# A change to a kernel

A Trainium2 kernel in Tile for eight cores. Each change is traced through the code before it is run; then its result is given, and at the end why.

## The inputs

From the reference program:

~~~python
kernel_name = 'mk_macaron_d1_jaxref_r4_24a286'
~~~

The reference program's inputs, by name, type and shape, before any split over the cores:

~~~text
L0_attn_x: bfloat16 [2, 2048, 256]
L0_attn_Wq: bfloat16 [256, 256]
L0_attn_bq: bfloat16 [256]
L0_attn_Wk: bfloat16 [256, 256]
L0_attn_bk: bfloat16 [256]
L0_attn_Wv: bfloat16 [256, 256]
L0_attn_bv: bfloat16 [256]
L0_attn_Wo: bfloat16 [256, 256]
L0_attn_bo: bfloat16 [256]
L0_ffn_gate_w: bfloat16 [16, 256]
L0_ffn_Wg: bfloat16 [16, 512, 256]
L0_ffn_Wu: bfloat16 [16, 512, 256]
L0_ffn_Wd: bfloat16 [16, 256, 512]
L0_ffn_Ws_g: bfloat16 [512, 256]
L0_ffn_Ws_u: bfloat16 [512, 256]
L0_ffn_Ws_d: bfloat16 [256, 512]
~~~

## The kernel

This version passes the check below. Parts that the changes do not touch are left out, as marked.

~~~python
import numpy as np
import ml_dtypes
import concourse.bass as bass
from concourse import mybir
from concourse.libnrt import (
    PhysicalAddress,
    get_dma_mask_from_physical,
    logical_to_physical_core_id,
)
from concourse.kernels.custom_comms.operand import DstId, remote_transfer
BF = mybir.dt.bfloat16
F32 = mybir.dt.float32
I32 = mybir.dt.int32
U32 = mybir.dt.uint32
U16 = mybir.dt.uint16
I16 = mybir.dt.int16
F16 = mybir.dt.float16
A = mybir.AluOpType
ACTF = mybir.ActivationFunctionType
AX = mybir.AxisListType
PSUM = bass.MemoryType.PSUM
P = 128
NT = 16
D = 256
FF = 512
T = 16
STEPS = (2048, 128, 8, 1, 16)
EPS = 1e-5
G4 = ("core_b", "hbm")
SAFE = 64.0
def input_shard_spec():
    return {
        "L0_attn_x": ("core_a", None, None),
        "L0_attn_Wq": (G4, None),
        "L0_attn_Wk": (G4, None),
        "L0_attn_Wv": (G4, None),
        "L0_attn_bq": (G4,),
        "L0_attn_bk": (G4,),
        "L0_ffn_Wg": (G4, None, None),
        "L0_ffn_Wu": (G4, None, None),
        "L0_ffn_Wd": (G4, None, None),
    }
def _consts():
# ... lines 44 to 50 left out
    f["iota16"] = np.tile(np.arange(16, dtype=np.float32), (P, 1))
# ... lines 52 to 97 left out
    tok = np.tile(np.arange(16)[None, :] * P + p[:, None], (1, 4))
    row, exp = np.arange(P) // 4, np.arange(P) % 4
    same = (exp[:, None] == exp[None, 0:64]).astype(np.float32)
# ... lines 101 to 104 left out
def _pack(d, np_dt):
    off, cols, c = {}, [], 0
    for k, v in d.items():
        off[k] = (c, v.shape[1])
        cols.append(v)
        c += v.shape[1]
    return off, np.concatenate(cols, 1).astype(np_dt), c
NODE = 128
NOSYNC = mybir.DependencyInfo(mybir.DependencyClass.NoSync, mybir.DependencyReason.SCHED_ONLY)
SYNC = mybir.DependencyInfo(mybir.DependencyClass.Sync, mybir.DependencyReason.DATA)
def _phys(lg, node_id):
    return logical_to_physical_core_id(lg, node_id, trn_type="TRN2")
def exchange(tc, sends, outs, expect, after=(), to=None):
# ... lines 118 to 120 left out
    ) as cc:
        same = [_phys(l, 0) for l in range(NODE)] == [_phys(l, 1) for l in range(NODE)]
        for arm in tc.SwitchCoreId([mybir.EngineType.Pool], n=NODE if same else 4 * NODE):
# ... lines 124 to 127 left out
            for i, piece in enumerate(sends(me)):
# ... lines 129 to 147 left out
                if trs:
                    sent = cc.remote_dma_fused(trs)
                    for d in after:
                        tc.add_manual_dep(sent.ins, d.name, SYNC, reason="sends what these accumulate")
# ... lines 152 to 159 left out
def kernel(tc, ins, outs):
    nc = tc.nc
    V, S, G, PE, SP = nc.vector, nc.scalar, nc.gpsimd, nc.tensor, nc.sync
# ... lines 163 to 179 left out
    with es:
        cst = es.enter_context(tc.tile_pool(name="cst", bufs=1))
        pers = es.enter_context(tc.tile_pool(name="pers", bufs=1))
        x_sb = pers.tile([P, NT, D], BF, name="x_sb", tag="rec")
        xv = x.rearrange("(j p) d -> p j d", p=P)
        idb = cst.tile([P, P], BF, name="idb")
        SP.dma_start(out=idb[:], in_=idram[:])
        g_sb = cst.tile([16, D], BF, name="g_sb")
# ... lines 188 to 192 left out
        cb = cst.tile([P, bn], BF, name="cb")
        cf = cst.tile([P, fn], F32, name="cf")
        x_own = pers.tile([P, 4, D], BF, name="x_own")
# ... lines 196 to 199 left out
        ch = cst.tile([P, hn], F16, name="ch")
        def F(k):
            o, n = foff[k]
            return cf[:, o : o + n]
        def B(k):
            o, n = boff[k]
            return cb[:, o : o + n]
        def H(k):
            o, n = hoff[k]
            return ch[:, o : o + n]
        ident = idb[:]
        iox = cst.tile([P, 2, 16, 32], I16, name="iox")
        thr16 = cst.tile([P, len(STEPS), T, 4], I16, name="thr16")
        mhalf = cst.tile([P, 4], F32, name="mhalf")
        G.memset(mhalf[:], -0.5)
        ones = cst.tile([P, P], BF, name="ones")
        V.memset(ones[:], 1.0)
        zero512 = cst.tile([P, 512], BF, name="zero512")
        V.memset(zero512[:], 0.0)
        rank_read = cst.tile([P, 1], BF, name="rank_read")
        V.tensor_copy(out=rank_read[:], in_=ones[:, bass.ds(own_v, 1)])
        wT = es.enter_context(tc.tile_pool(name="wT", bufs=1))
        sm = es.enter_context(tc.tile_pool(name="sm", bufs=2))
        work = es.enter_context(tc.tile_pool(name="work", bufs=2))
        wes = contextlib.ExitStack()
        wst = wes.enter_context(tc.tile_pool(name="wst", bufs=2))
        for o_, i_ in ((cf, fdram), (ch, hdram), (cb, bdram)):
            SP.dma_start(out=o_[:], in_=i_[:])
        def load(eng, out, in_):
            d = eng.dma_start(out=out, in_=in_)
            tc.add_manual_dep(d.ins, xload.name, SYNC, reason="the token rows come first")
        wgT = wT.tile([P, 4, 2, FF], BF, name="wgT")
        wuT = wT.tile([P, 4, 2, FF], BF, name="wuT")
        wdT = wT.tile([P, 4, 4, D], BF, name="wdT")
        wsgT = wT.tile([P, 2, FF], BF, name="wsgT")
        wsuT = wT.tile([P, 2, FF], BF, name="wsuT")
        wsdT = wT.tile([P, 4, D], BF, name="wsdT")
        def load_t(out, in_):
            d = SP.dma_start_transpose(out=out, in_=in_)
            tc.add_manual_dep(d.ins, xload.name, SYNC, reason="the token rows come first")
# ... lines 240 to 246 left out
        tab = [nc.dram_tensor(f"tab{i}", [2048, 264], U16) for i in range(2)]
        accd = [nc.dram_tensor(f"accd{i}", [2048, D], BF) for i in range(2)]
        zero = cst.tile([P, D], BF, name="zero")
        G.memset(zero[:], 0.0)
        wqkT = wT.tile([P, 2, 2, P], BF, name="wqkT")
        wvT = wT.tile([P, 2, 64], BF, name="wvT")
        woT = wT.tile([P, 4, D + 32], BF, name="woT")
        bqk_pad = wT.tile([P, 2], F32, name="bqk_pad")
        btot = wT.tile([1, D + 32], BF, name="btot")
        gT = wT.tile([P, 2, 16], BF, name="gT")
        gTf = wT.tile([P, 2, 16], F32, name="gTf")
        gs = wT.tile([P, 16], F32, name="gs")
        def chain(after, inst):
            if after is not None:
                tc.add_manual_dep(inst.ins, after.name, NOSYNC, reason="the engine takes the work in this order")
            return inst.ins
        def ln_stats(src, n):
            st = sm.tile([P, n, 6], F32, name=f"st{n}")
            mv = sm.tile([P, n, 2], F32, name=f"mv{n}")
            sd = sm.tile([P, n], F32, name=f"sd{n}")
            r = sm.tile([P, n], F32, name=f"rstd{n}")
            q = 4 if n == NT else 2
            for j in range(n):
                V.bn_stats(out=st[:, j], in_=src[:, j])
                stats_done = V.bn_aggr(out=mv[:, j], in_=st[:, j]).ins
                if j % q == q - 1:
                    c = slice(j + 1 - q, j + 1)
                    i_ = G.tensor_scalar(out=sd[:, c], in0=mv[:, c, 1], scalar1=EPS, scalar2=None, op0=A.add)
                    if j >= q:
                        tc.add_manual_dep(i_.ins, powed.name, NOSYNC, reason="one after the other")
                    powed = G.tensor_tensor(out=r[:, c], in0=sd[:, c], in1=mhalf[:, 0:q], op=A.pow).ins
            return mv, r, stats_done, powed
        def neg_mean(mv, r, n, after):
            nm = sm.tile([P, n], F32, name=f"nm{n}")
            chain(after, V.scalar_tensor_tensor(out=nm[:], in0=mv[:, :, 0], scalar=-1.0, in1=r[:], op0=A.mult, op1=A.mult))
            return nm
        def warm(ps, n, after, **kw):
            t = ps.tile([P, 3, 512] if kw["tag"] == "S" else [P, 1, 512], F32, name="warm", **kw)[:, 0]
            for _ in range(n):
                after = chain(after, PE.matmul(t, ones[:], zero512[:], start=True, stop=True, skip_group_check=True))
            return after
        def transpose_w2(ps, src, dst, eng, after=None):
            t = ps.tile([P, 2, FF], BF, tag="tr", bufs=2, name="trt")
            for kd in range(2):
                for f in range(4):
                    after = chain(after, PE.transpose(t[:, kd, f * P : f * P + P], src[:, f, kd * P : kd * P + P], ident))
            eng(dst, t[:])
            return after
        def transpose_wd(ps, src, dst, eng, after=None):
            t = ps.tile([P, 4, D], BF, tag="tr", bufs=2, name="trt")
            for f in range(4):
                for kd in range(2):
                    after = chain(after, PE.transpose(t[:, f, kd * P : kd * P + P], src[:, kd, f * P : f * P + P], ident))
            eng(dst, t[:])
            return after
        def softmax16(lg, raw, mean, g_sum, rs, n):
# ... lines 303 to 305 left out
            mx = sm.tile([P, n], F32, name=f"mx{n}")
# ... lines 307 to 310 left out
            sm_ = sm.tile([P, n], F32, name=f"sum{n}")
            V.tensor_reduce(out=sm_[:], in_=lg, axis=AX.X, op=A.add)
            V.reciprocal(out=sm_[:], in_=sm_[:])
            return sm_, scaled
        def topk(ps, sc, between):
            TH = lambda step: thr16[:, STEPS.index(step)]
            small = lambda name, dt=I16: sm.tile([P, NT, 4], dt, name=name)
            nbc = lambda n: n.unsqueeze(1).to_broadcast([P, NT, 4])
            key = small("key")
            V.tensor_scalar(out=key[:], in0=sc, scalar1=32768.0, scalar2=32767.0, op0=A.mult, op1=A.min)
            mm = None
            def count(k, hi, hstep, lo, lstep, TL, mm):
                ch = work.tile([P, NT, T, 4], BF, name="ch")
                cl = work.tile([P, NT, TL, 4], BF, name=f"cl{TL}")
                at_ = ps.tile([64, TL, 4], F32, tag="e", bufs=2, name="at_")
                v = None
                for j0, j1 in ((0, 10), (10, NT)):
                    v = chain(v, V.tensor_tensor(
                        out=ch[:, j0:j1], in0=hi[:, j0:j1].unsqueeze(2).to_broadcast([P, j1 - j0, T, 4]),
                        in1=TH(hstep).unsqueeze(1).to_broadcast([P, j1 - j0, T, 4]), op=A.is_ge,
                    ))
                    if j0 == 0 and callable(lo):
                        lo, v = lo(v)
                for j0, j1 in ((0, 10), (10, NT)):
                    v = chain(v, V.tensor_tensor(
                        out=cl[:, j0:j1], in0=lo[:, j0:j1].unsqueeze(2).to_broadcast([P, j1 - j0, TL, 4]),
                        in1=TH(lstep)[:, 0:TL].unsqueeze(1).to_broadcast([P, j1 - j0, TL, 4]), op=A.is_ge,
                    ))
                    for j in range(j0, j1):
                        mm = chain(mm, PE.matmul(
                            at_[:].rearrange("p t e -> p (t e)"), ch[:, j].rearrange("p t e -> p (t e)"),
                            cl[:, j].rearrange("p t e -> p (t e)"), start=(j == 0), stop=(j == NT - 1),
                        ))
                ats = sm.tile([64, TL, 4], F16, name=f"ats{TL}")
# ... lines 345 to 347 left out
                cnt = ps.tile([64, TL, 4], F32, tag="e", bufs=2, name="cnt")
                mm = chain(mm, PE.matmul(cnt[:], H("here")[0:64], ats[:], start=True, stop=False))
                mm = chain(mm, PE.matmul(
                    cnt[:], H("above")[0:64], ats[:, 0:1].to_broadcast([64, TL, 4]), start=False, stop=True
                ))
                ind = sm.tile([64, TL, 4], F16, name=f"ind{TL}")
                tot = sm.tile([64, 1], F16, name="tot")
# ... lines 355 to 358 left out
                n = ps.tile([P, 4], F32, tag="e", bufs=2, name="n")
                mm = chain(mm, PE.matmul(n[:], tot[:].to_broadcast([64, P]), H("exp")[0:64], start=True, stop=True))
                return n[:], between(k, mm, v)
            nib = small("nib")
# ... lines 363 to 368 left out
            cut = small("cut")
            V.tensor_scalar(out=cut[:], in0=off[:], scalar1=128.0, scalar2=127.0, op0=A.add, op1=A.min)
            def low(step, src, dst):
                def f(v):
                    return dst, chain(v, V.tensor_scalar(out=dst[:], in0=src[:], scalar1=step, scalar2=None, op0=A.bitwise_and))
                return f
# ... lines 375 to 378 left out
            key = small("key")
            V.tensor_scalar(out=key[:], in0=fine[:], scalar1=255.0, scalar2=0.0, op0=A.min, op1=A.max)
            n, mm = count(2, key, 16, low(15, key, small("nib")), 1, 16, mm)
            kv = key[:].rearrange("p j e -> p e j")
            M = sm.tile([P, 4, 2, NT], BF, name="M")
            for i, op in enumerate((A.is_gt, A.is_equal)):
                V.scalar_tensor_tensor(
                    out=M[:, :, i], in0=kv, scalar=1.0, in1=n.unsqueeze(2).to_broadcast([P, 4, NT]), op0=A.add, op1=op
                )
            mf = M[:].rearrange("p e c j -> p (e c j)")
            run = sm.tile([P, P], BF, name="run")
            V.tensor_tensor_scan(out=run[:], data0=F("half"), data1=mf, initial=0.0, op0=A.mult, op1=A.add)
            cs = ps.tile([P, P], F32, tag="e", bufs=2, name="cs")
            PE.matmul(cs[:], B("trim1"), mf, start=True, stop=False)
            mm = PE.matmul(cs[:], ones[:], run[:], start=False, stop=True).ins
            rank = sm.tile([P, 4, 2, NT], F32, name="rank")
            V.tensor_tensor(out=rank[:].rearrange("p e c j -> p (e c j)"), in0=cs[:], in1=mf, op=A.mult)
            pos = sm.tile([P, 4, NT], I16, name="pos")
            V.scalar_tensor_tensor(out=pos[:], in0=rank[:, :, 0], scalar=-1.0, in1=rank[:, :, 1], op0=A.add, op1=A.add)
            return pos, mm
        def route(ps, pos, e0):
            pf = pos[:, e0 : e0 + 2].rearrange("p e j -> p (e j)")
            dig = sm.tile([P, 2, 32], I16, name="dig")
            for i, m in enumerate((-16, 15)):
                V.tensor_scalar(out=dig[:, i], in0=pf, scalar1=m, scalar2=None, op0=A.bitwise_and)
            hot = work.tile([P, 2, 16, 32], F16, name="hot", bufs=2)
# ... lines 405 to 408 left out
            Bl = work.tile([P, 16, 32], F16, name="Bl", bufs=2)
# ... lines 410 to 412 left out
            t16 = ps.tile([16, 2, 16], F32, tag="e", bufs=2, name="t16")
            for e in range(2):
                for j in range(NT):
                    c = 16 * e + j
                    PE.matmul(t16[:, e], hot[:, 0, :, c], Bl[:, :, c], start=(j == 0), stop=(j == NT - 1))
            t16s = sm.tile([16, 32], F16, name="t16s")
            V.tensor_copy(out=t16s[:], in_=t16[:].rearrange("p a b -> p (a b)"))
            sp = ps.tile([P, 2, 32], F32, tag="e", bufs=2, name="sp")
            for k in range(2):
                spread = PE.matmul(sp[:, k], H("spread")[0:16, k * P : k * P + P], t16s[:], start=True, stop=True)
            pr = sm.tile([P, 4, 16], F32, name="pr")
            V.tensor_tensor(
# ... lines 425 to 427 left out
            idx = sm.tile([P, 2, 2], I32, name="idx", bufs=4)
            with nc.allow_low_precision("a sum with one nonzero term"):
                last = V.tensor_reduce(out=idx[:].rearrange("p k e -> p (k e)"), in_=pr[:], axis=AX.X, op=A.add)
            return idx, last.ins, spread.ins
        def ffn(ps, stage, sc, xs, xo, base, done, between=None, idle=None, nwarm=0):
            def glu_half(xT, wg, wu, n, h, f0, after):
                step = 512 // n
                gp = ps.tile([P, step, n], F32, tag="g", bufs=2, name="gp")
                up = ps.tile([P, step, n], F32, tag="u", bufs=2, name="up")
# ... lines 437 to 442 left out
                ga = work.tile([P, step, n], BF, name="ga", bufs=3)
# ... lines 444 to 446 left out
            hs = work.tile([P, 4, 512], BF, name="hs", bufs=1)
            half = []
            def shared_piece(i, after):
                f0 = i // 2
                if i % 2 == 0:
                    half[:] = [
                        ps.tile([P, 512], F32, tag="g", bufs=2, name="gp"), ps.tile([P, 512], F32, tag="u", bufs=2, name="up")
                    ]
                for kd in range(2):
                    after = chain(after, PE.matmul(
                        half[i % 2][:], (wsgT, wsuT)[i % 2][:, kd, f0 * P : f0 * P + P], xs[:, kd], start=(kd == 0), stop=(kd == 1),
                    ))
                if i % 2:
                    ga = work.tile([P, 2, 256], BF, name="ga", bufs=3)
                    gv = ga[:].rearrange("p a b -> p (a b)")
                    S.activation(out=gv, in_=half[0][:], func=ACTF.Gelu)
                    late.append((f0, gv, half[1]))
                return after
            late = []
            def shared_mult(after):
                while late:
                    f0, gv, up = late.pop()
                    chain(after, V.scalar_tensor_tensor(out=hs[:, f0], in0=gv, scalar=0.5, in1=up[:], op0=A.mult, op1=A.mult))
            if between is None:
                def between(k, after, compared):
                    shared_mult(compared)
                    for i in (2 * k, 2 * k + 1):
                        after = shared_piece(i, after)
                    return warm(ps, 2, after, tag="tr", bufs=2)
            pos, sorted_ = topk(ps, sc, between)
            shared_mult(sorted_)
            if xs is not None:
                warm(ps, 6, sorted_, tag="g", bufs=2)
            xg = []
            idxs = []
            for e0 in (0, 2):
                idx, routed, PE_last = route(ps, pos, e0)
                idxs += [idx[:, :, 0:1], idx[:, :, 1:2]]
                for e in range(2):
                    for k in range(2):
                        t = work.tile([P, 264], U16, name="xg", bufs=8)
# ... lines 488 to 492 left out
            if xs is None:
                xs, mm = xo(sorted_)
                for i in range(6):
                    mm = shared_piece(i, mm)
                    shared_mult(None)
            else:
                mm = warm(ps, 10, PE_last, tag="g", bufs=2)
            def rows(e, mm, dv):
                tp = ps.tile([P, 2, 256], BF, tag="tr", bufs=2, name="tp")
                for kd in range(2):
                    for k in range(2):
                        mm = chain(
                            mm, PE.transpose(tp[:, kd, k * P : k * P + P], xg[2 * e + k][:, kd * P : kd * P + P].bitcast(BF), ident)
                        )
                xgT = work.tile([P, 2, 256], BF, name="xgT")
                return mm, chain(dv, V.tensor_copy(out=xgT[:], in_=tp[:])), xgT
            scat = []
            def down(e, h, mm):
                o = [ps.tile([P, D], F32, tag="e", bufs=2, name="eop") for _ in range(2)]
# ... lines 512 to 514 left out
                for k in range(2):
                    w = xg[2 * e + k][:, 256:264].bitcast(F32)[:, e : e + 1]
                    eo = work.tile([P, D], BF, name="eo", bufs=4)
# ... lines 518 to 524 left out
                    for o_ in scat[2 * e - 2 : 2 * e] if e else []:
                        tc.add_manual_dep(sd, o_.name, SYNC, reason="accumulates after the previous expert")
# ... lines 527 to 529 left out
            for e in range(4):
                h = work.tile([P, 4, 256], BF, name="he", bufs=2)
# ... lines 532 to 541 left out
                elif e < 3:
                    tc.add_manual_dep(dv2, dv.name, NOSYNC, reason="the next rows are ready sooner")
# ... lines 544 to 546 left out
            acc = pers.tile([P, 4, D], F32, name="acc")
            for a2 in range(2):
                o = ps.tile([P, 2, D], F32, tag="e", bufs=2, name="so")
                for a in range(2):
                    for f in range(4):
                        last = PE.matmul(
                            o[:, a], hs[:, f, (2 * a2 + a) * P : (2 * a2 + a + 1) * P], wsdT[:, f],
                            start=(f == 0), stop=(f == 3),
                        ).ins
                V.tensor_tensor(out=acc[:, 2 * a2 : 2 * a2 + 2], in0=o[:], in1=base[:, 2 * a2 : 2 * a2 + 2], op=A.add)
            last = idle(last) or last
            if nwarm:
                warm(ps, nwarm, last, tag="g", bufs=2)
            rec = pers.tile([P, 2, 4, 2, D], BF, name="rec", tag="rec")
            def sends(me):
                b0 = me - me % 4
                return [
                    [
                        (
                            b0 + w, rec[:, a2, me % 4],
                            accd[stage][512 * w + 256 * a2 : 512 * w + 256 * a2 + 256, :].rearrange("(a p) d -> p a d", p=P), 4,
                        )
                        for w in range(4)
                    ]
                    for a2 in range(2)
                ]
            exchange(tc, sends, [rec[:, 0], rec[:, 1]], 16, scat[-2:])
            for a2 in range(2):
                o = ps.tile([P, 2, D], F32, tag="e", bufs=2, name="rs")
                for s in range(4):
                    last = PE.matmul(
                        o[:].rearrange("p a d -> p (a d)"), ident,
                        rec[:, a2, s].rearrange("p a d -> p (a d)"),
                        start=(s == 0), stop=(s == 3),
                    ).ins
                done(a2, o[:], acc[:, 2 * a2 : 2 * a2 + 2])
                summed.append(last)
        with tc.tile_pool(name="ps1", bufs=1, space=PSUM) as ps, tc.tile_pool(name="f1", bufs=1) as f1:
            warm(ps, 7, None, tag="g", bufs=2)
            g0 = ps.tile([P, 2, 16], BF, tag="tr", bufs=2, name="g0")
# ... lines 587 to 590 left out
            g1 = ps.tile([P, 16], F32, tag="e", bufs=2, name="g1")
# ... lines 592 to 594 left out
            raw = ps.tile([P, NT, 16], F32, tag="e", bufs=2, name="raw")
            for q in range(4):
                t = ps.tile([P, 2, 512], BF, tag="tr", bufs=2, name="xt")
# ... lines 598 to 600 left out
                xT = work.tile([P, 2, 512], BF, name="xT")
# ... lines 602 to 606 left out
            warm(ps, 24, lastraw, tag="g", bufs=2)
            mv, rs, _, pow16 = ln_stats(x_sb, NT)
            i_ = chain(pow16, G.tensor_copy(out=thr16[:].rearrange("p k t e -> p (k t e)"), in_=F("thr")))
            lg = f1.tile([P, NT, 16], F32, name="lg")
            sc1 = f1.tile([P, NT, 4], F32, name="sc1")
            ssum, scaled = softmax16(lg[:], raw[:], mv[:, :, 0], gs[:], rs[:], NT)
            V.tensor_tensor(
                out=sc1[:], in0=lg[:, :, bass.ds(own_v * 4, 4)], in1=ssum[:].unsqueeze(2).to_broadcast([P, NT, 4]), op=A.mult
            )
            nm = neg_mean(mv, rs, NT, scaled)
            tabs = work.tile([P, NT, 264], U16, name="tabs", tag="st", bufs=1)
            G.tensor_copy(out=tabs[:, :, 256:264].bitcast(F32), in_=sc1[:])
            for j in range(NT):
                o_ = tabs[:, j, 0:256].bitcast(BF)
                tabbed = G.tensor_scalar(
# ... lines 622 to 624 left out
            for i in range(2):
                SP.dma_start(
                    out=accd[i][:].rearrange("(p j) d -> p j d", p=P), in_=zero[:].unsqueeze(1).to_broadcast([P, NT, D])
                )
            wq_sb = wst.tile([64, 3, D], BF, name="wq_sb", bufs=1)
            for i, n in enumerate(("Wq", "Wk", "Wv")):
                SP.dma_start(out=wq_sb[:, i], in_=ins["L0_attn_" + n][:])
            bqk = wst.tile([64, 2], BF, name="bqk", bufs=1)
            SP.dma_start(out=bqk[:, 0:1], in_=ins["L0_attn_bq"][:].unsqueeze(1))
            SP.dma_start(out=bqk[:, 1:2], in_=ins["L0_attn_bk"][:].unsqueeze(1))
            bias = wst.tile([P, 4], BF, name="bias", bufs=1)
            SP.dma_start(out=bias[:, 0:2], in_=ins["L0_attn_bv"][:].rearrange("(k p) -> p k", p=P))
            SP.dma_start(out=bias[:, 2:4], in_=ins["L0_attn_bo"][:].rearrange("(k p) -> p k", p=P))
            bo_sb = wst.tile([1, D], BF, name="bo_sb", bufs=1)
            SP.dma_start(out=bo_sb[:], in_=ins["L0_attn_bo"][:].unsqueeze(0))
            wo_nat = wst.tile([P, 2, D], BF, name="wo_nat", bufs=1)
            SP.dma_start(out=wo_nat[:], in_=ins["L0_attn_Wo"][:].rearrange("(k p) i -> p k i", p=P))
            xno = f1.tile([P, 4, D], U16, name="xno")
# ... lines 643 to 645 left out
            xnoT = f1.tile([P, 2, 512], BF, name="xnoT")
            def between(k, after, compared):
                return warm(ps, 5, after, tag="tr", bufs=2)
            def xno_late(after):
                t = ps.tile([P, 2, 512], BF, tag="tr", bufs=2, name="xt")
                for kd in range(2):
                    for a in range(4):
                        after = chain(after, PE.transpose(t[:, kd, a * P : a * P + P], xno[:, a, kd * P : kd * P + P].bitcast(BF), ident))
                S.copy(out=xnoT[:], in_=t[:])
                return xnoT[:], warm(ps, 4, after, tag="tr", bufs=2)
            def attention_weights(last):
                last = warm(ps, 4, last, tag="g", bufs=2)
                for i in range(2):
                    t = ps.tile([P, 2, P], F32, tag="e", bufs=2, name="wqp")
                    for kd in range(2):
                        PE.matmul(t[:, kd], wq_sb[:, i, kd * P : kd * P + P], B("permq")[0:64], start=True, stop=True)
                    S.copy(out=wqkT[:, i], in_=t[:])
                t = ps.tile([P, 2, 64], F32, tag="e", bufs=2, name="wvp")
                for kd in range(2):
                    PE.matmul(t[:, kd], wq_sb[:, 2, kd * P : kd * P + P], ident[0:64, 0:64], start=True, stop=True)
                S.copy(out=wvT[:], in_=t[:])
                t = ps.tile([P, 2], F32, tag="e", bufs=2, name="bqp")
                PE.matmul(t[:], B("permq")[0:64], bqk[:], start=True, stop=True)
                V.tensor_copy(out=bqk_pad[:], in_=t[:])
                wop = wst.tile([P, 2, 16, 32], BF, name="wop", bufs=1)
                V.memset(wop[:], 0.0)
                V.tensor_copy(out=wop[:, :, :, 0:16], in_=wo_nat[:].rearrange("p k (h i) -> p k h i", i=16))
                for s in range(4):
                    t = ps.tile([P, D], BF, tag="tr", bufs=2, name="wot")
# ... lines 675 to 677 left out
                t = ps.tile([P, 4, 16], F32, tag="e", bufs=2, name="wogp")
# ... lines 679 to 685 left out
                wg_nat = ps.tile([P, 2, 16], F32, tag="e", bufs=2, name="wg_nat")
                for ki in range(2):
                    for ko in range(2):
                        last = PE.matmul(
                            wg_nat[:, ki], wo_nat[:, ko, ki * P : ki * P + P], gT[:, ko], start=(ko == 0), stop=(ko == 1)
                        ).ins
                biasf = wst.tile([P, 4], F32, name="biasf", bufs=1)
                S.copy(out=biasf[:], in_=bias[:])
                wgf = wst.tile([P, 2, 16], F32, name="wgf", bufs=1)
                S.copy(out=wgf[:], in_=wg_nat[:])
                warm(ps, 3, last, tag="g", bufs=2)
                wnT = wst.tile([P, 2, D], BF, name="wnT", bufs=1)
                t = ps.tile([P, 2, D], BF, tag="tr", bufs=2, name="wnt")
# ... lines 699 to 702 left out
                t = ps.tile([1, D], F32, tag="e", bufs=2, name="btp")
# ... lines 704 to 706 left out
                t = ps.tile([1, 16], F32, tag="e", bufs=2, name="btg")
                for ki in range(2):
                    PE.matmul(t[:], biasf[:, ki : ki + 1], wgf[:, ki], start=(ki == 0), stop=False)
                for ki in range(2):
                    last = PE.matmul(t[:], biasf[:, 2 + ki : 3 + ki], gTf[:, ki], start=False, stop=(ki == 1)).ins
                V.tensor_copy(out=btot[:, D : D + 16], in_=t[:])
                V.tensor_tensor(out=btot[:, D + 16 : D + 32], in0=t[:], in1=btot[:, D : D + 16], op=A.subtract)
                return last
            summed = []
            x1e = pers.tile([P, 4, D + 32], F32, name="x1e")
            x1 = x1e[:, :, 0:D]
            G.memset(x1e[:, :, D + 16 : D + 32], 0.0)
            def done1(a2, o, acc):
                V.tensor_tensor(out=x1[:, 2 * a2 : 2 * a2 + 2], in0=o, in1=acc, op=A.add)
            ffn(ps, 0, sc1[:], None, xno_late, x_own, done1, between, attention_weights, 5)
            x1T = work.tile([P, 2, 512], F32, name="x1T", tag="hs", bufs=1)
            last = warm(ps, 2, summed[-1], tag="g", bufs=2)
            x1t = [ps.tile([P, 512], F32, tag="u", bufs=2, name="x1t") for _ in range(2)]
            for a in range(4):
                for kd in range(2):
                    last = chain(last, PE.transpose(x1t[kd][:, a * P : a * P + P], x1[:, a, kd * P : kd * P + P], F("ident")))
            for kd in range(2):
                S.copy(out=x1T[:, kd], in_=x1t[kd][:])
            last = warm(ps, 7, last, tag="g", bufs=2)
            mv1, rs1, stats1, powed1 = ln_stats(x1, 4)
            xn1 = f1.tile([P, 4, D], BF, name="xn1")
# ... lines 733 to 737 left out
            xn1T = pers.tile([P, 2, 512], BF, name="xn1T")
            for a2 in range(2):
                t = ps.tile([P, 2, 256], BF, tag="tr", bufs=2, name="xt")
                for a in range(2):
                    for kd in range(2):
                        last = chain(last, PE.transpose(t[:, kd, a * P : a * P + P], xn1[:, 2 * a2 + a, kd * P : kd * P + P], ident))
                copied = S.copy(out=xn1T[:, :, 256 * a2 : 256 * a2 + 256], in_=t[:]).ins
            table = cst.tile([P, 1], F32, name="table")
            chain(copied, S.activation(out=table[:], in_=ones[:, 0:1], func=ACTF.Exp))
            t = ps.tile([P, 4, 16], F32, tag="e", bufs=2, name="x1g")
            for a in range(4):
                for kd in range(2):
                    last = chain(last, PE.matmul(t[:, a], x1T[:, kd, a * P : a * P + P], gTf[:, kd], start=(kd == 0), stop=(kd == 1)))
            S.copy(out=x1e[:, :, D : D + 16], in_=t[:])
            warm(ps, 12, last, tag="g", bufs=2)
        wes.close()
        xall = pers.tile([P, 4, 2, 512], BF, name="xall", tag="part")
# ... lines 755 to 763 left out
        recy = pers.tile([P, 4, 512], BF, name="recy")
        with tc.tile_pool(name="at", bufs=1) as at:
            ropet = work.tile([P, 2048], F32, name="ropet", tag="st", bufs=1)
            for h in range(4):
                SP.dma_start(out=ropet[32 * h : 32 * h + 32], in_=rdram[:])
            Qt = at.tile([P, 2048], BF, name="Qt")
            Kt = at.tile([P, 2048], BF, name="Kt")
            Vt = at.tile([P, NT, 4, 32], BF, name="Vt")
            V.memset(Vt[:], 1.0)
            yT = at.tile([P, 4, 512], BF, name="yT")
            def qkv_v(ps, o):
                tv = ps.tile([P, 4, 64], F32, tag="O", bufs=2, name="tv")
                for a in range(4):
                    for kd in range(2):
                        PE.matmul(tv[:, a], xall[:, o, kd, a * P : a * P + P], wvT[:, kd], start=(kd == 0), stop=(kd == 1))
                return V.tensor_copy(out=Vt[:, 4 * o : 4 * o + 4, :, 0:16], in_=tv[:].rearrange("p a (h i) -> p a h i", i=16))
            rotated = {}
            def proj(o, i, t):
                for kd in range(2):
                    PE.matmul(t, wqkT[:, i, kd], xall[:, o, kd], start=(kd == 0), stop=(kd == 1))
                tr = at.tile([P, 512], BF, name="qkr", bufs=3)
                rotated[o, i] = tr
                return V.scalar_tensor_tensor(
                    out=tr[:], in0=t, scalar=bqk_pad[:, i : i + 1], in1=ropet[:, o * 512 : o * 512 + 512], op0=A.add, op1=A.mult,
                )
            def rope(o, i, t, act=False):
                tb = slice(o * 512, o * 512 + 512)
                PE.matmul(t, B("msum"), rotated[o, i][:], start=True, stop=True)
                if i == 1:
                    return V.tensor_scalar(out=Kt[:, tb], in0=t, scalar1=F("onesb"), scalar2=None, op0=A.add)
                if act:
                    return S.copy(out=Qt[:, tb], in_=t)
                return V.tensor_copy(out=Qt[:, tb], in_=t)
            def steps(ps, o):
                spare = lambda: ps.tile([P, 512], F32, tag="O", bufs=2, name="pj1")[:]
                return [
                    lambda: proj(o, 0, spare()), lambda: rope(o, 0, spare()),
                    lambda: proj(o, 1, spare()), lambda: rope(o, 1, spare()), lambda: qkv_v(ps, o),
                ]
            def groups_of(q0, w):
                d = q0 // P
                if w == 512:
                    bk = [[(kt, h, 0, 0, 512)] for kt in range(d + 1) for h in range(4)]
                    bk += [[(d + 1, h, 0, 128, 384), (d + 3, h, 384, 384, 128)] for h in range(4)]
                    bk += [[(d + 2, h, 0, 256, 256)] for h in range(4)]
                else:
                    bk = [[(kt, h, 0, 0, 256), (kt + 1, h, 256, 0, 256)] for kt in range(0, d, 2) for h in range(4)]
                    bk += [[(d, h, 0, 0, 256), (d + 1, h, 256, 128, 128)] for h in range(4)]
                n = len(bk) - 4
                return [bk[i : min(i + 3, n)] for i in range(0, n, 3)] + [bk[n : n + 2], bk[n + 2 :]]
            CHUNKS = ((0, 512), (512, 512), (1024, 512), (1536, 256), (1792, 256))
            def attention(ps, before):
                def emit_s(q0, g):
                    t = ps.tile([P, 3, 512], F32, tag="S", bufs=2, name="St")
                    for n, bank in enumerate(g):
                        for kt, h, off, c0, w in bank:
                            PE.matmul(
                                t[:, n, off : off + w], Kt[32 * h : 32 * h + 32, kt * P : kt * P + P],
                                Qt[32 * h : 32 * h + 32, q0 + c0 : q0 + c0 + w], start=True, stop=True,
                            )
                    if len(g) == 2:
                        for _ in range(2 if q0==0 else 0):
                            PE.matmul(t[:, 2], ones[:], zero512[:], start=True, stop=True, skip_group_check=True)
                    p = at.tile([P, 3, 512], BF, name="Pt", bufs=6)
                    wd = g[0][-1][2] + g[0][-1][4]
                    S.activation(out=p[:, 0 : len(g), 0:wd], in_=t[:, 0 : len(g), 0:wd], func=ACTF.Exp, scale=0.25)
                    offs = {}
                    for n, bank in enumerate(g):
                        for kt, h, off, c0, w in bank:
                            if kt * P >= q0:
                                offs.setdefault(off, []).append(n)
                    for off, ns in offs.items():
                        v = p[:, ns[0] : ns[-1] + 1, off : off + P]
                        masked = V.tensor_tensor(
                            out=v, in0=v, in1=B("tri").unsqueeze(1).to_broadcast([P, len(ns), P]), op=A.mult
                        ).ins
                    masks.append(masked if offs else masks[-1])
                    return [(bank, p[:, n]) for n, bank in enumerate(g)]
                def norm(q0, w, O):
                    if w == 512:
                        oc = at.tile([P, w], F32, name="oc", bufs=1)
                        V.tensor_copy(out=oc[:], in_=O[:])
                        O = oc
                    dn = at.tile([P, w], F32, name=f"dn{w}", bufs=1)
                    V.stream_shuffle(dn[:], O[:, 0:w], [16 + i % 16 for i in range(32)])
                    rd = at.tile([P, w], F32, name=f"rd{w}", bufs=1)
                    for c in range(0, w, 256):
                        V.reciprocal(out=rd[:, c : c + 256], in_=dn[:, c : c + 256])
                    c = q0 % 512
                    V.tensor_tensor(out=yT[:, q0 // 512, c : c + w], in0=O[:, 0:w], in1=rd[:], op=A.mult)
                def emit_pv(q0, w_, quad, O):
                    d = q0 // P
                    final = quad[0][0][0][0] == d + 2 or (w_ == 256 and quad[0][0][0][0] == d)
                    for i in range(len(quad[0][0])):
                        for bank, p in quad:
                            kt, h, off, c0, w = bank[i]
                            pv = PE.matmul(
                                O[32 * h : 32 * h + 32, c0 : c0 + w], Vt[:, kt, h], p[:, off : off + w],
                                start=(kt == 0), stop=(final and i == len(bank) - 1), skip_group_check=True,
                            )
                    live[:] = [] if final else [(O, w_)]
                    if final:
                        norm(q0, w_, O)
                    return pv.ins
                def dummy(o, n):
                    for _ in range(n):
                        PE.matmul(o, ones[:], zero512[:, 0 : o.shape[-1]], start=False, stop=False, skip_group_check=True)
                pend = []
                live = []
                masks = [None] * 4
                def flush(keep):
                    last = None
                    while len(pend) >= 4 + keep:
                        last = emit_pv(pend[0][0], pend[0][1], [(b_, p_) for _, _, b_, p_, _ in pend[:4]], pend[0][4])
                        del pend[:4]
                    return last if not pend else None
                for c, (q0, w) in enumerate(CHUNKS):
                    O = ps.tile([P, 512], F32, tag="O", bufs=2, name="O")
                    gs_ = groups_of(q0, w)
                    for n, g in enumerate(gs_):
                        for f in before.get((c, n), ()):
                            done = f()
                            if done is not None:
                                chain(masks[-2], done)
                        pend += [(q0, w, b_, p_, O) for b_, p_ in emit_s(q0, g)]
                        flush(3 if c == 4 and n >= 8 else 7)
                        left = len(gs_) - n
                        if live and not before.get((c, n)) and c > 0 and left > 3 and n > 0:
                            dummy(live[0][0][:, 0 : live[0][1]], 2 * (512 // live[0][1]))
                last = flush(0)
                return lambda n: warm(ps, n, last, tag="S", bufs=2)
            flag = at.tile([1, 1], I32, name="flag")
            sqs = at.tile([P, 4, 2, 512], BF, name="sqs")
            guard_t = {}
            def squares(c):
                for i, t in enumerate((Qt, Kt)):
                    v = t[:, c * 512 : c * 512 + 512]
                    G.tensor_tensor(out=sqs[:, c, i], in0=v, in1=v, op=A.mult)
            def norms(ps):
                n2 = ps.tile([P, 512], F32, tag="O", bufs=2, name="n2")
                for c in range(4):
                    for i, w in enumerate(("lq", "lk")):
                        PE.matmul(n2[32 * c : 32 * c + 32], B(w), sqs[:, c, i], start=(i == 0), stop=(i == 1), skip_group_check=True)
                guard_t["m"] = at.tile([P, 1], F32, name="n2m")
                V.tensor_reduce(out=guard_t["m"][:], in_=n2[:], axis=AX.X, op=A.max)
            def guard(ps):
                nt = ps.tile([1, P], F32, tag="O", bufs=2, name="n2t")
                PE.transpose(nt[:], guard_t["m"][:], F("ident"))
                n8 = at.tile([1, 32], F32, name="n8")
                V.tensor_reduce(out=n8[:], in_=nt[:].rearrange("p (c k) -> p k c", c=4), axis=AX.X, op=A.max)
                n4 = at.tile([1, 4], F32, name="n4")
                V.tensor_tensor(out=n4[:], in0=n8[:, 0:4], in1=n8[:, 4:8], op=A.mult)
                n1 = at.tile([1, 1], F32, name="n1")
                V.tensor_reduce(out=n1[:], in_=n4[:], axis=AX.X, op=A.max)
                V.tensor_scalar(out=flag[:], in0=n1[:], scalar1=(4.0 * SAFE) ** 2, scalar2=None, op0=A.is_gt)
            def true_max():
                with tc.tile_pool(name="psm", bufs=1, space=PSUM) as ps:
                    red = at.tile([P, 64, 4], F32, name="red")
                    V.memset(red[:], -1e30)
                    for h in range(4):
                        for qt in range(NT):
                            for c in range(qt // 4 + 1):
                                n = min(4, qt + 1 - 4 * c) * P
                                t = ps.tile([P, 512], F32, tag="m", bufs=4, name="mt")
                                PE.matmul(
                                    t[:, 0:n], Qt[32 * h : 32 * h + 32, qt * P : qt * P + P],
                                    Kt[32 * h : 32 * h + 32, c * 512 : c * 512 + n], start=True, stop=True,
                                )
                                if c == qt // 4:
                                    V.scalar_tensor_tensor(
                                        out=t[:, n - P : n], in0=B("ut"), scalar=-1e30, in1=t[:, n - P : n], op0=A.mult, op1=A.add
                                    )
                                V.tensor_reduce(out=red[:, 16 * h + qt, c : c + 1], in_=t[:, 0:n], axis=AX.X, op=A.max)
                    mneg = at.tile([P, 64], F32, name="mneg")
                    V.tensor_reduce(out=mneg[:], in_=red[:], axis=AX.X, op=A.max)
                    V.tensor_scalar(out=mneg[:], in0=mneg[:], scalar1=-1.0, scalar2=None, op0=A.mult)
                    for i in range(3):
                        hb = at.tile([P, 64], BF, name="hb", bufs=1)
                        V.tensor_copy(out=hb[:], in_=mneg[:])
                        V.tensor_tensor(out=mneg[:], in0=mneg[:], in1=hb[:], op=A.subtract)
                        t = ps.tile([64, P], BF, tag="m", bufs=4, name="mtt")
                        PE.transpose(t[:], hb[:], ident)
                        hs_ = at.tile([64, P], BF, name="hs_", bufs=1)
                        V.tensor_copy(out=hs_[:], in_=t[:])
                        for h in range(4):
                            SP.dma_start(
                                out=Qt[32 * h + 16 + i : 32 * h + 17 + i, :].rearrange("o (a b) -> o a b", a=NT), in_=hs_[16 * h : 16 * h + 16, :]
                            )
            with tc.tile_pool(name="ps3", bufs=1, space=PSUM) as ps:
                t3 = [ps.tile([P, 3, 512], F32, tag="S", bufs=2, name="pj") for _ in range(2)]
                for i in (1, 0):
                    proj(0, i, t3[i][:, 0])
                busy = lambda i, n: [
                    PE.matmul(t3[i][:, 2], ones[:], zero512[:], start=True, stop=True, skip_group_check=True) for _ in range(n)
                ]
                busy(0, 2)
                keyed = rope(0, 1, t3[1][:, 1]).ins
                busy(1, 1)
                rope(0, 0, t3[0][:, 1], True)
                chain(keyed, qkv_v(ps, 0))
                s1, s2, s3 = steps(ps, 1), steps(ps, 2), steps(ps, 3)
                keep_warm = attention(
                    ps,
                    {
                        (0, 1): [lambda: chain(keyed, s1[0]()) and None],
                        (0, 2): [s1[1]],
                        (0, 3): [s1[2]],
# ... lines 971 to 989 left out
            yall = work.tile([P, 8, 4, D], BF, name="yall", tag="st", bufs=1)
            G.memset(yall[:], 0.0)
            bad = nc.values_load(flag[0:1, 0:1], min_val=0, max_val=1)
            with tc.If(bad):
                true_max()
                with tc.tile_pool(name="ps5", bufs=1, space=PSUM) as ps:
# ... lines 996 to 1002 left out
        with tc.tile_pool(name="ps4", bufs=1, space=PSUM) as ps, tc.tile_pool(name="f2", bufs=1) as f2:
            x2e = pers.tile([P, 4, D + 32], F32, name="x2e")
# ... lines 1005 to 1007 left out
            for a in range(4):
                wo.append(ps.tile([P, D + 32], F32, tag="e" if a % 2 == 0 else "u", bufs=2, name="wo"))
                PE.matmul(wo[a][:], ones[0:1, :], btot[:], start=True, stop=False)
            for a, o in enumerate(wo):
                for s in range(4):
                    last = PE.matmul(o[:], recy[:, s, a * P : a * P + P], woT[:, s], start=False, stop=(s == 3))
                V.tensor_tensor(out=x2e[:, a], in0=o[:], in1=x1e[:, a], op=A.add)
            warm(ps, 18, last.ins, tag="g", bufs=2)
            lp = f2.tile([P, 4, 16], F32, name="lp")
            V.tensor_tensor(out=lp[:], in0=x2e[:, :, D : D + 16], in1=x2e[:, :, D + 16 : D + 32], op=A.add)
            mv2, rs2, stats2, _ = ln_stats(x2, 4)
            lg2 = f2.tile([P, 4, 16], F32, name="lg2")
            ssum, scaled = softmax16(lg2[:], lp[:], mv2[:, :, 0], gs[:], rs2[:], 4)
            scs = pers.tile([P, 4, 4, 4], F32, name="scs")
# ... lines 1022 to 1025 left out
            scr = pers.tile([P, 4, 4, 4], F32, name="scr")
            xr = pers.tile([P, 4, 4, D], BF, name="xr", tag="rec")
            nm2 = neg_mean(mv2, rs2, 4, scaled)
            xn2b = pers.tile([P, 4, D], BF, name="xn2b")
            for a in range(4):
                if a < 2:
                    i_ = V.tensor_scalar(
                        out=xn2b[:, a], in0=x2[:, a], scalar1=rs2[:, a : a + 1], scalar2=nm2[:, a : a + 1], op0=A.mult, op1=A.add
                    )
                else:
                    i_ = S.activation(
                        out=xn2b[:, a], in_=x2[:, a], func=ACTF.Identity, scale=rs2[:, a : a + 1], bias=nm2[:, a : a + 1]
                    )
                tc.add_manual_dep(i_.ins, scored.name, NOSYNC, reason="the scores are sent first")
# ... lines 1040 to 1057 left out
            t = ps.tile([P, 2, 512], BF, tag="tr", bufs=2, name="xt")
            for kd in range(2):
                for a in range(4):
                    last = PE.transpose(t[:, kd, a * P : a * P + P], xn2b[:, a, kd * P : kd * P + P], ident).ins
            warm(ps, 6, last, tag="g", bufs=2)
            xn2Tb = f2.tile([P, 2, 512], BF, name="xn2Tb")
            S.copy(out=xn2Tb[:], in_=t[:])
# ... lines 1065 to 1068 left out
            yb = pers.tile([P, 4, D], BF, name="yb")
            ov = out.rearrange("(r a p) d -> p r a d", r=8, p=P)
            halves = (slice(0, 2), slice(2, 4))
            def done2(a2, o, acc):
                V.tensor_tensor(out=yb[:, halves[a2]], in0=o, in1=acc, op=A.add)
            ffn(ps, 1, sc2, xn2Tb[:], None, x2, done2, None, lambda last: None, 22)
            exchange(
                tc,
                lambda me: [
                    [(0, yall[:, me, a].rearrange("p a d -> p (a d)"), yb[:, a].rearrange("p a d -> p (a d)"), 8)] if me else []
                    for a in halves
                ],
# ... lines 1081 to 1088 left out
~~~

## The check

Each version is built for the chip and then run in the instruction-level simulator with its race detector on. The run must end, and the outputs must be finite and agree with the reference within bounds. A version can fail by a data race, a semaphore race, a deadlock, NaN or inf, wrong values, a read of memory that it has not written, or a refusal by the build. The simulator fills memory that was never written with NaN and refuses most reads of bytes that still belong to an earlier tile. Tile gives a tile its slot at its first write; tiles of one tag take their slots in the order in which the code first writes them, while other ready work may be reordered; a deadlock over slots is found when the kernel is built.

## Change 1, to the kernel above

~~~diff
--- before.py
+++ after.py
@@ -808,7 +808,15 @@
                     bk += [[(d + 2, h, 0, 256, 256)] for h in range(4)]
                 else:
                     bk = [[(kt, h, 0, 0, 256), (kt + 1, h, 256, 0, 256)] for kt in range(0, d, 2) for h in range(4)]
-                    bk += [[(d, h, 0, 0, 256), (d + 1, h, 256, 128, 128)] for h in range(4)]
+                    diag = [[(d, h, 0, 0, 256), (d + 1, h, 256, 128, 128)] for h in range(4)]
+                    if d == NT - 2:
+                        bk = diag + bk[:-4] + [
+                            [(d - 2 + i, h, 256 * (h % 2) + 128 * i, c, P) for i in range(2) for h in (g, g + 1)]
+                            for c in (0, P) for g in (0, 2)
+                        ]
+                        n = len(bk) - 4
+                        return [bk[0:2], bk[2:4]] + [bk[i : i + 3] for i in range(4, n, 3)] + [bk[n : n + 2], bk[n + 2 :]]
+                    bk += diag
                 n = len(bk) - 4
                 return [bk[i : min(i + 3, n)] for i in range(0, n, 3)] + [bk[n : n + 2], bk[n + 2 :]]
             CHUNKS = ((0, 512), (512, 512), (1024, 512), (1536, 256), (1792, 256))
@@ -825,7 +833,7 @@
                         for _ in range(2 if q0==0 else 0):
                             PE.matmul(t[:, 2], ones[:], zero512[:], start=True, stop=True, skip_group_check=True)
                     p = at.tile([P, 3, 512], BF, name="Pt", bufs=6)
-                    wd = g[0][-1][2] + g[0][-1][4]
+                    wd = max(b[2] + b[4] for b in g[0])
                     S.activation(out=p[:, 0 : len(g), 0:wd], in_=t[:, 0 : len(g), 0:wd], func=ACTF.Exp, scale=0.25)
                     offs = {}
                     for n, bank in enumerate(g):
@@ -848,21 +856,26 @@
                     V.stream_shuffle(dn[:], O[:, 0:w], [16 + i % 16 for i in range(32)])
                     rd = at.tile([P, w], F32, name=f"rd{w}", bufs=1)
                     for c in range(0, w, 256):
-                        V.reciprocal(out=rd[:, c : c + 256], in_=dn[:, c : c + 256])
+                        V.reciprocal(out=rd[:, c : min(w, c + 256)], in_=dn[:, c : min(w, c + 256)])
                     c = q0 % 512
                     V.tensor_tensor(out=yT[:, q0 // 512, c : c + w], in0=O[:, 0:w], in1=rd[:], op=A.mult)
                 def emit_pv(q0, w_, quad, O):
                     d = q0 // P
-                    final = quad[0][0][0][0] == d + 2 or (w_ == 256 and quad[0][0][0][0] == d)
+                    kt0, c0 = quad[0][0][0][0], quad[0][0][0][3]
+                    half = len(quad) == 2
+                    final = (kt0 == d + 2 or (w_ == 256 and kt0 == d)) if d < NT - 2 else half and c0 > 0
+                    first = 0 if d < NT - 2 else d
                     for i in range(len(quad[0][0])):
                         for bank, p in quad:
                             kt, h, off, c0, w = bank[i]
                             pv = PE.matmul(
                                 O[32 * h : 32 * h + 32, c0 : c0 + w], Vt[:, kt, h], p[:, off : off + w],
-                                start=(kt == 0), stop=(final and i == len(bank) - 1), skip_group_check=True,
+                                start=(kt == first), stop=(final and i == len(bank) - 1), skip_group_check=True,
                             )
-                    live[:] = [] if final else [(O, w_)]
-                    if final:
+                    live[:] = [] if final or half else [(O, w_)]
+                    if half:
+                        norm(q0 + c0, P, O[:, c0 : c0 + P])
+                    elif final:
                         norm(q0, w_, O)
                     return pv.ins
                 def dummy(o, n):
@@ -873,23 +886,24 @@
                 masks = [None] * 4
                 def flush(keep):
                     last = None
-                    while len(pend) >= 4 + keep:
-                        last = emit_pv(pend[0][0], pend[0][1], [(b_, p_) for _, _, b_, p_, _ in pend[:4]], pend[0][4])
-                        del pend[:4]
+                    while len(pend) >= 4 + keep or (pend and len(pend[0][2]) == 4 and len(pend) >= 2 + keep):
+                        n = 2 if len(pend[0][2]) == 4 else 4
+                        last = emit_pv(pend[0][0], pend[0][1], [(b_, p_) for _, _, b_, p_, _ in pend[:n]], pend[0][4])
+                        del pend[:n]
                     return last if not pend else None
                 for c, (q0, w) in enumerate(CHUNKS):
                     O = ps.tile([P, 512], F32, tag="O", bufs=2, name="O")
                     gs_ = groups_of(q0, w)
                     for n, g in enumerate(gs_):
+                        left = len(gs_) - n
                         for f in before.get((c, n), ()):
                             done = f()
                             if done is not None:
                                 chain(masks[-2], done)
                         pend += [(q0, w, b_, p_, O) for b_, p_ in emit_s(q0, g)]
-                        flush(3 if c == 4 and n >= 8 else 7)
-                        left = len(gs_) - n
+                        flush(2 if c == 4 and left < 3 else 3 if c == 4 and n >= 8 else 7)
                         if live and not before.get((c, n)) and c > 0 and left > 3 and n > 0:
-                            dummy(live[0][0][:, 0 : live[0][1]], 2 * (512 // live[0][1]))
+                            dummy(live[0][0][:, 0 : live[0][1]], 2)
                 last = flush(0)
                 return lambda n: warm(ps, n, last, tag="S", bufs=2)
             flag = at.tile([1, 1], I32, name="flag")
~~~

### Trace

1. Hunks in order.
   - `groups_of`: for d == 14 (chunk 4) the four diagonal banks move to the front, and the kt 12/13 banks become four banks of four 128-wide pieces.
   - `emit_s`: `wd` is the maximum extent over the first bank.
   - `norm`: the reciprocal slice is clipped to w.
   - `emit_pv`: `first`, `half` and `final` are redefined, and each half is normed on its own.
   - `flush`: pops two entries when the head of `pend` is a four-piece bank.
   - Chunk loop: `left` moves up, the keep is 2 at the end, and each dummy call issues 2 matmuls.
   - Touched: PSUM tags "S" and "O", SBUF "Pt", and new tags dn128 and rd128.

2. `groups_of(1792, 256)`. d = 14, and kt = 0..12 by two gives 28 banks. The new list is 4 diagonal + 24 + 4 = 32, with n = 28. The groups are [0:2], [2:4], eight of three from 4 to 27, [28:30] and [30:32], so 12 groups. The old code gave ten from range(0,28,3) plus two, also 12, so indices (4, n) stay in range. The `g` inside the comprehension is a local name.

3. New bank for c = 0, g = 0: (12,0,0,0,128), (12,1,256,0,128), (13,0,128,0,128), (13,1,384,0,128). Bank 29 has heads 2 and 3; banks 30 and 31 have c = 128. Offsets 0, 128, 256 and 384 tile 512 columns without overlap. Key tiles 0..11, 12/13 and 14/15 cover every causal tile for both query halves.

4. `wd`. Diagonal: max(256, 384) = 384. Columns 0:256 and 256:384 are written before the Exp reads 0:384. Four-piece: 512, all written. The w = 512 lists give 512 or 256 as before. No unwritten column is read.

5. Masks. kt 14 gives offs[0] = [0,1] and kt 15 gives offs[256] = [0,1]. For kt 12/13, 1664 < 1792, so no mask is needed and `masks[-1]` is repeated. `off:off+P` is the diagonal square in both masked cases.

6. `flush`, by hand. Emitted totals are multiples of 4 per chunk, so `pend` holds 8 on entering chunk 4.
   - n=0: 10. n=1: 12→8. n=2: 11→7. n=3: 10. n=4: 13→9. n=5: 12→8. n=6: 11→7. n=7: 10.
   - n=8, keep 3: 13→9→5. n=9: 8→4. n=10, keep 2: 6→2. n=11: the head has four pieces and 4 >= 2+2, so 4→2. `flush(0)` pops the last two.
   - Pops of 4 never straddle the pairs, since 28 is a multiple of 4. Each pair is one c with all four heads.

7. Can "Pt" with 6 slots deadlock, now that four two-bank groups follow each other? Before n=1 the 10 pending banks lie in groups of sizes 1 (rest of a three), 3, 2, 2 and 2, which is five tiles. The new one is the sixth. It fits, and the pop that follows leaves four groups. After that the groups are larger and fewer tiles are live.

8. `emit_pv` on the first chunk 4 quad. `first` = 14, so piece 0 starts with (14,h,0,0,256) on O[32h:32h+32, 0:256], and piece 1 adds kt 15 to columns 128:256 with start False. The Trainium skill's PSUM page says the start clears bits for the bank and the quadrants written, and each head has its own quadrant, so heads do not clear each other. kt = 0 no longer starts there, so nothing resets the sum. For d = 12, `first` is 0 and `final` reduces to the old test.

9. Is a half read before its group is stopped? With c = 0, `final` is False, so no stop is given. In the passing code columns 0:128 of chunk 4 also never receive one: only the kt 15 piece, on 128:256, does. The PSUM page states that `last_mm` has no effect, and the calls carry `skip_group_check=True`.

10. `norm(1792 + c0, P, O[:, c0:c0+P])`: yT columns 256:384, then 384:512, of index 3. The reciprocal slice is 0:128. dn128 and rd128 add 1 KiB per partition; the total cannot be formed from the print. VectorE reads columns 0:128 of bank O while TensorE has the second half to write there. Tile serializes two engines on one bank of one tensor, so that pair is ordered.

11. Dummies. At n=1 `live` is chunk 3's O before its final quad. At n=2 that quad pops and `live` empties. At n=4 it is chunk 4's O, whose columns 0:256 all have bits set by kt 14. Zero is added.
    The "O" first writes follow code order, with one long-lived tile and short ones. The `before` entries for chunk 4 are among lines 971 to 989, left out.

12. Score matmuls of the new banks. `emit_s` writes `t[:, n, off : off + w]` from `Kt[32 * h : 32 * h + 32, ...]` and `Qt[32 * h : ...]`. K is 32, so head h is row tile 32h.
    For bank 28 the successive instructions are row tile 0 to columns 0:128, row tile 32 to 256:384, row tile 0 to 128:256, and row tile 32 to 384:512. All go to the same 2 KiB bank `t[:, 0]`, on all 128 output partitions.
    In every old list each bank carries one head: both pieces of `[(kt, h, 0, 0, 256), (kt + 1, h, 256, 0, 256)]` use the same h, and different heads go to different n. The moved diagonal banks keep this.

13. Does anything order row tile 0 against row tile 32 here? The Trainium skill's TensorE page says matmuls in distinct row groups run concurrently, starting about 4 ns apart. Its PSUM page says different row tiles may not access one bank at the same time, that software must synchronize them, and that disjoint columns do not help: error 1004 at 4 or more fp32 columns. These are 128 columns.
    Tile gives two TensorE instructions queue order only, and names different row tiles into one bank as the exception to its safety. No `chain` or manual dependency is placed between these matmuls, and even a NOSYNC edge would give only queue order. The suspicion stands, for banks 28 to 31.

14. Elsewhere, PV uses K = 128 with column tiles 32h, one full row tile, so O has no such conflict. The two banks of a group are separate banks of `t`, as before.

15. Weighing. Index arithmetic, pops, slots, accumulation and halves close. The one fault found is step 12: concurrent row tiles into one PSUM bank, met at group 10 of chunk 4 on every core. The values would agree if the matmuls ran one by one, so the failure expected is a reported PSUM bank conflict. The remaining doubt is whether the detector treats row tiles as concurrent.

Verdict before the run: it fails with a data race (chance of passing: 27 in 100).

### Result

The version failed with a data race.

~~~text
concourse.bass_interp.WorkerRaceCondition: Worker process crashed during simulation: 1 (exit code 1), 2 (exit code 1), 3 (exit code 1), 4 (exit code 1), 5 (exit code 1), 6 (exit code 1), 7 (exit code 1), 8 (exit code 1)
Worker 1 raised bass_rust.PsumBankConflict: PSUM bank conflict (core 0): PE WRITE(St_3531) and the earlier PE WRITE(St_3531) both use PSUM bank 3, partitions 0-31, and nothing orders them: the earlier instruction is PE instruction #2019 and engine PE is only synchronized with PE instructions through #1969. PSUM collision: two Tensor Engine matmuls from different row tiles (stationary operands at SBUF partitions 0 and 32, tiling mode 32x128) write the same PSUM bank quadrant (partitions 0-127 and 0-127) without ordering. The PE array runs different row tiles of one tiling mode concurrently; on  [cut]
Prior Instruction I-3532 :  PE Matmult out=[dt.float32@St_3531_set:[[1536, 128], [1, 128]]] in=[dt.bfloat16@Qt_2723_set+1792:[[2048, 32], [1, 128]], dt.bfloat16@Kt_2724_set+1536:[[2048, 32], [1, 128]]] start_tensor_calc=True stop_tensor_calc=True tile_size=(32, 128) tile_position=(0, 0) ldweights=False  layer=timed_kernel
Current Instruction I-3533 :  PE Matmult out=[dt.float32@St_3531_set+256:[[1536, 128], [1, 128]]] in=[dt.bfloat16@Qt_2723_set+67328:[[2048, 32], [1, 128]], dt.bfloat16@Kt_2724_set+67072:[[2048, 32], [1, 128]]] start_tensor_calc=True stop_tensor_calc=True tile_size=(32, 128) tile_position=(32, 0) ldweights=False  layer=timed_kernel
Prior Instruction Traceback:
File "kernel.py", line 979, in kernel
keep_warm = attention(
File "kernel.py", line 903, in attention
pend += [(q0, w, b_, p_, O) for b_, p_ in emit_s(q0, g)]
File "kernel.py", line 828, in emit_s
PE.matmul(
Current Instruction Traceback:
File
~~~

## Trying a fix

Step 12 found it. I-3532 and I-3533 are the kt 12 scores of heads 0 and 1, columns 0 and 256 of `St_3531`, PSUM bank 3, from row tiles 0 and 32. PE instruction #2019 is ordered only through #1969. Each bank needs one head.

~~~diff
--- before.py
+++ after.py
@@ -811,10 +811,6 @@
                     diag = [[(d, h, 0, 0, 256), (d + 1, h, 256, 128, 128)] for h in range(4)]
                     if d == NT - 2:
-                        bk = diag + bk[:-4] + [
-                            [(d - 2 + i, h, 256 * (h % 2) + 128 * i, c, P) for i in range(2) for h in (g, g + 1)]
-                            for c in (0, P) for g in (0, 2)
-                        ]
-                        n = len(bk) - 4
-                        return [bk[0:2], bk[2:4]] + [bk[i : i + 3] for i in range(4, n, 3)] + [bk[n : n + 2], bk[n + 2 :]]
+                        bk = diag + bk[:-4] + [[(d - 2, h, 0, c, P), (d - 1, h, P, c, P)] for c in (0, P) for h in range(4)]
+                        return [bk[0:2], bk[2:4]] + [bk[i : i + 3] for i in range(4, len(bk), 3)]
                     bk += diag
                 n = len(bk) - 4
@@ -863,5 +859,5 @@
                     d = q0 // P
                     kt0, c0 = quad[0][0][0][0], quad[0][0][0][3]
-                    half = len(quad) == 2
+                    half = quad[0][0][0][4] == P
                     final = (kt0 == d + 2 or (w_ == 256 and kt0 == d)) if d < NT - 2 else half and c0 > 0
                     first = 0 if d < NT - 2 else d
@@ -887,8 +883,7 @@
                 def flush(keep):
                     last = None
-                    while len(pend) >= 4 + keep or (pend and len(pend[0][2]) == 4 and len(pend) >= 2 + keep):
-                        n = 2 if len(pend[0][2]) == 4 else 4
-                        last = emit_pv(pend[0][0], pend[0][1], [(b_, p_) for _, _, b_, p_, _ in pend[:n]], pend[0][4])
-                        del pend[:n]
+                    while len(pend) >= 4 + keep:
+                        last = emit_pv(pend[0][0], pend[0][1], [(b_, p_) for _, _, b_, p_, _ in pend[:4]], pend[0][4])
+                        del pend[:4]
                     return last if not pend else None
                 for c, (q0, w) in enumerate(CHUNKS):
@@ -902,5 +897,5 @@
                                 chain(masks[-2], done)
                         pend += [(q0, w, b_, p_, O) for b_, p_ in emit_s(q0, g)]
-                        flush(2 if c == 4 and left < 3 else 3 if c == 4 and n >= 8 else 7)
+                        flush(2 if c == 4 and left < 2 else 3 if c == 4 and n >= 8 else 7)
                         if live and not before.get((c, n)) and c > 0 and left > 3 and n > 0:
                             dummy(live[0][0][:, 0 : live[0][1]], 2)
~~~

Every score bank again holds one head, so one row tile writes it. Chunk 4 has 36 banks in 13 groups. From n=8 `pend` ends at 5, 4, 3, 6, then 8 falls to 4; the second half goes in `flush(0)`. No more Pt tiles are live than before. The fault may have hidden another in the split norms, but the halves, bits and bank ordering recount cleanly. Chance of passing: 86 in 100.

The patched version passed the check.

The run confirms the cure: both writes to a bank now come from one row tile; it was not run on a chip. It gives up the packing, since four full banks become eight half-filled ones, with one more group and Exp, and takes back the two-entry pops. The cause's "PE instruction #2019 is ordered only through #1969" misreads: #2019 is the earlier write, and engine PE is synchronized through #1969. No hunk was tested alone.

## Why change 1 failed

The Trainium skill's PSUM page gives the rule: different row tiles may not write one bank × quadrant at the same time, and software has to order them. TensorE queue order does not. Before the change one h per bank protected these lines, because the row tile follows from `32 * h : 32 * h + 32`.

On a chip the page reports error 1004 for such writes at 4 or more fp32 columns, and these are 128 wide. This kernel on a chip: not run.

The trace in hindsight. The forecast was right. Step 12 decided it by finding two heads in one bank, and step 13 found nothing that orders them.

The recount of step 6 holds for the failing version: 10, 8, 7, 10, 9, 8, 7, 10, 5, 4, 2, 2, then the last two. Step 7's five Pt tiles before n=1 also hold.

The result settles step 15's doubt: the checker does treat row tiles as concurrent. Step 11's `before` entries rested on lines left out, as it said. The trace named no second fault, and the patched version, which keeps a separate `norm` for each half, met none in the check.

To carry over. When pieces are repacked into shared PSUM banks, list the stationary operand's start partition for every matmul that writes each bank; two row tiles of one tiling mode in one bank × quadrant conflict even at disjoint columns unless something beyond TensorE queue order separates them.
